# Credit scratch tensors, the accumulator-scaling semaphore and the store wait of the weight-splitting loop

A Trainium2 kernel in raw Bass, reviewed for correctness before it was run.

## The reference

~~~python
import numpy as np
import jax
import jax.numpy as jnp
def _softmax(x, axis=-1):
    return jax.nn.softmax(x, axis=axis)
def _gelu(x):
    return jax.nn.gelu(x, approximate=True)
def _silu(x):
    return jax.nn.silu(x)
def _sigmoid(x):
    return jax.nn.sigmoid(x)
def _layernorm(x, axis=-1, eps=1e-05):
    m = jnp.mean(x, axis=axis, keepdims=True)
    v = jnp.var(x, axis=axis, keepdims=True)
    return (x - m) / jnp.sqrt(v + eps)
def _scatter_add(tgt, idx, src, axis=0):
    return tgt.at[idx].add(src)
def _segment_sum(src, seg, n):
    return jax.ops.segment_sum(src, seg, n)
kernel_name = 'mk_adj_ffn_d1_adj_r2_54eb05'
def setup_inputs(seed: int=0):
    np.random.seed(seed)
    _w = jnp.asarray
    def _rec_inputs():
        import jax
        import jax.numpy as jnp
        _gk = jax.random.key(seed)
        x = -0.000929 + 1 * jax.random.normal(jax.random.fold_in(_gk, 1), (1354, 256), jnp.float32)
        _a = jax.random.bernoulli(jax.random.fold_in(_gk, 2), 0.00590842, (1354, 1354))
        _af = _a.astype(jnp.float32)
        _af = _af * jax.random.uniform(jax.random.fold_in(_gk, 3), (1354, 1354), jnp.float32, 0.05, 5.22011)
        adj = _af
        return (x, adj)
    x, adj = _rec_inputs()
    def _L0_gnn_setup():
        import jax, jax.numpy as jnp
        import numpy as np
        N = 1024
        HID = 256
        H = 8
        key = jax.random.key(seed)
        ks = jax.random.split(key, 8)
        x = jax.random.normal(ks[0], (N, HID), dtype=jnp.float32)
        sp = jax.random.normal(ks[1], (N, N), dtype=jnp.float32)
        zero_mask = jax.random.uniform(ks[2], (N, N)) < 0.2
        spatial_encoding = jnp.where(zero_mask, 0.0, sp)
        edge_encoding = jax.random.normal(ks[3], (N, N), dtype=jnp.float32)
        s = 1.0 / np.sqrt(HID)
        Wq = jax.random.normal(ks[4], (HID, HID * H), dtype=jnp.float32) * s
        Wk = jax.random.normal(ks[5], (HID, HID * H), dtype=jnp.float32) * s
        Wv = jax.random.normal(ks[6], (HID, HID * H), dtype=jnp.float32) * s
        Wout = jax.random.normal(ks[7], (HID * H, HID), dtype=jnp.float32) * (1.0 / np.sqrt(HID * H))
        return {'x': x, 'spatial_encoding': spatial_encoding, 'edge_encoding': edge_encoding, 'Wq': Wq, 'Wk': Wk, 'Wv': Wv, 'Wout': Wout}
    _L0_gnn_all = _L0_gnn_setup()
    _L0_gnn_in = {k: v for k, v in _L0_gnn_all.items() if k in ('Wq', 'Wk', 'Wv', 'Wout')}
    del _L0_gnn_all
    def _L0_ffn_setup():
        import jax, jax.numpy as jnp
        import numpy as np
        D_MODEL = 256
        D_FF = 1024
        NUM_EXPERTS = 8
        TOP_K = 2
        key = jax.random.key(seed)
        ks = jax.random.split(key, 7)
        B, S = (4, 1024)
        x = jax.random.normal(ks[0], (B, S, D_MODEL), dtype=jnp.float32)
        Wg = jax.random.normal(ks[1], (D_MODEL, NUM_EXPERTS), dtype=jnp.float32) * (1.0 / np.sqrt(D_MODEL))
        bg = jnp.zeros((NUM_EXPERTS,), dtype=jnp.float32)
        W1 = jax.random.normal(ks[2], (NUM_EXPERTS, D_MODEL, D_FF), dtype=jnp.float32) * (1.0 / np.sqrt(D_MODEL))
        b1 = jnp.zeros((NUM_EXPERTS, D_FF), dtype=jnp.float32)
        W2 = jax.random.normal(ks[3], (NUM_EXPERTS, D_FF, D_MODEL), dtype=jnp.float32) * (1.0 / np.sqrt(D_FF))
        b2 = jnp.zeros((NUM_EXPERTS, D_MODEL), dtype=jnp.float32)
        return {'x': x, 'Wg': Wg, 'bg': bg, 'W1': W1, 'b1': b1, 'W2': W2, 'b2': b2}
    _L0_ffn_all = _L0_ffn_setup()
    _L0_ffn_in = {k: v for k, v in _L0_ffn_all.items() if k in ('Wg', 'bg', 'W1', 'b1', 'W2', 'b2')}
    del _L0_ffn_all
    return {'x': x, 'adj': adj, 'L0_gnn_Wq': _L0_gnn_in['Wq'], 'L0_gnn_Wk': _L0_gnn_in['Wk'], 'L0_gnn_Wv': _L0_gnn_in['Wv'], 'L0_gnn_Wout': _L0_gnn_in['Wout'], 'L0_ffn_Wg': _L0_ffn_in['Wg'], 'L0_ffn_bg': _L0_ffn_in['bg'], 'L0_ffn_W1': _L0_ffn_in['W1'], 'L0_ffn_b1': _L0_ffn_in['b1'], 'L0_ffn_W2': _L0_ffn_in['W2'], 'L0_ffn_b2': _L0_ffn_in['b2']}
def reference(x, adj, L0_gnn_Wq, L0_gnn_Wk, L0_gnn_Wv, L0_gnn_Wout, L0_ffn_Wg, L0_ffn_bg, L0_ffn_W1, L0_ffn_b1, L0_ffn_W2, L0_ffn_b2):
    import jax
    import jax.numpy as jnp
    def _L0_gnn_ref(x, spatial_encoding, edge_encoding, Wq, Wk, Wv, Wout):
        import jax, jax.numpy as jnp
        import numpy as np
        N = 1024
        HID = 256
        H = 8
        n, d = x.shape
        h = Wq.shape[1] // d
        scale = d ** (-0.5)
        q = (x @ Wq).reshape(h, n, d)
        k = (x @ Wk).reshape(h, n, d)
        v = (x @ Wv).reshape(h, n, d)
        a = jnp.einsum('hnd,hmd->hnm', q, k) * scale
        a = a + spatial_encoding + edge_encoding
        mask = spatial_encoding == 0.0
        a = jnp.where(mask, -1000000.0, a)
        a = jax.nn.softmax(a, axis=-1)
        a = jnp.where(mask, 0.0, a)
        out = jnp.einsum('hnm,hmd->hnd', a, v)
        out = out.transpose(1, 0, 2).reshape(n, h * d)
        return out @ Wout
    def _L0_ffn_ref(x, Wg, bg, W1, b1, W2, b2):
        import jax, jax.numpy as jnp
        import numpy as np
        D_MODEL = 256
        D_FF = 1024
        NUM_EXPERTS = 8
        TOP_K = 2
        B, S, D = x.shape
        x_flat = x.reshape(-1, D)
        gate_logits = x_flat @ Wg + bg
        gate_logits = gate_logits - jnp.max(gate_logits, axis=-1, keepdims=True)
        gate_top_k, gate_idx = jax.lax.top_k(gate_logits, TOP_K)
        gate_scores = jax.nn.softmax(gate_top_k, axis=-1)
        h = jax.nn.gelu(jnp.einsum('td,edf->etf', x_flat, W1) + b1[:, None, :], approximate=False)
        expert_out = jnp.einsum('etf,efd->etd', h, W2) + b2[:, None, :]
        expert_out = jnp.transpose(expert_out, (1, 0, 2))
        topk_out = jnp.take_along_axis(expert_out, gate_idx[:, :, None], axis=1)
        moe_out = jnp.sum(topk_out * gate_scores[:, :, None], axis=1)
        return moe_out.reshape(B, S, D) + x
    x = x + _L0_gnn_ref(_layernorm(x, axis=-1), adj, adj, L0_gnn_Wq, L0_gnn_Wk, L0_gnn_Wv, L0_gnn_Wout)
    x = x + _L0_ffn_ref(_layernorm(x, axis=-1)[None], L0_ffn_Wg, L0_ffn_bg, L0_ffn_W1, L0_ffn_b1, L0_ffn_W2, L0_ffn_b2)[0]
    return x
_drawn_inputs = setup_inputs
def setup_inputs(seed=0):
    import zlib
    import numpy as np
    out = dict(_drawn_inputs(seed))
    spreads = {'L0_ffn_bg': (0.0, 0.1), 'L0_ffn_b1': (0.0, 0.354), 'L0_ffn_b2': (0.0, 0.1)}
    factors = {}
    for name, (base, spread) in spreads.items():
        noise = np.random.default_rng([zlib.crc32(name.encode()), seed]).standard_normal(out[name].shape)
        drawn = base * np.exp(spread * noise) if base else spread * noise
        out[name] = jnp.asarray(drawn.astype(out[name].dtype))
    for name, factor in factors.items():
        out[name] = (out[name] * factor).astype(out[name].dtype)
    return out
~~~

## The kernel before

This version passed the check below.

Parts that the change does not touch are left out, as marked.

~~~python
from contextlib import ExitStack
import concourse.bass as bass
from concourse import mybir
ALU = mybir.AluOpType
ACT = mybir.ActivationFunctionType
AX = mybir.AxisListType
F32 = mybir.dt.float32
F16 = mybir.dt.float16
I32 = mybir.dt.int32
U32 = mybir.dt.uint32
P = 128
N = 1354
D = 256
H = 8
E = 8
FF = 1024
DT = D // P
FT = FF // P
T = (N + P - 1) // P
TAIL = N - (T - 1) * P
TP = T // 2
NP = T * P
BLOCKS = (2 * N + E * (P - 1)) // P
WIN = N // 8 + 2
PAD = 16
QW = PAD + NP
CH = [(0, 512), (512, 512), (1024, N - 1024)]
PG = [(0, 4), (4, 4), (8, T - 8)]
GROUPS = 15
EPS = 1e-5
S_X = 2.0 ** 8
S_W = 2.0 ** 9
S_Q = 2.0 ** 5
S_V = 2.0 ** 8
S_P = 2.0 ** 12
S_H = 2.0 ** 6
S_LOGIT = S_Q * S_Q * 16.0
S_ACC = S_P * S_V
MASKED = -1.0e6 * S_LOGIT
# ... lines 40 to 46 left out
        return view if dt == F16 else view.bitcast(dt)
def build(nc, x, adj, Wq, Wk, Wv, Wout, Wg, bg, W1, b1, W2, b2, out, w_split, xs, ys):
    with ExitStack() as ctx:
        def sb(name, shape, dt):
            return ctx.enter_context(nc.sbuf_tensor(name, shape, dt))
        def sem(name):
            return ctx.enter_context(nc.semaphore(name))
        ARENA = 198528 // 2
        arena = sb("arena", [P, ARENA], F16)
        acc = sb("acc", [P, T, D], F32)
        ident = sb("ident", [P, P], F32)
        ident16 = sb("ident16", [P, P], F16)
        wscale = sb("wscale", [P, 1], F32)
        zero = sb("zero", [P, 1], F32)
        b1T = sb("b1T", [P, E * FT], F32)
        sums = sb("sums", [P, T], F32)
        rowmax = sb("rowmax", [P, T], F32)
        chunkmax = sb("chunkmax", [P, 4], F32)
        shift = sb("shift", [P, 1], F32)
        recip = sb("recip", [P, 1], F32)
        norm = sb("norm", [P, 1], F32)
        stats = sb("stats", [P, T, 6], F32)
        meanvar = sb("meanvar", [P, T, 2], F32)
        std = sb("std", [P, T], F32)
        rstd = sb("rstd", [P, T], F32)
        m = Map(arena)
        wqkv = [m.take(2 * DT * H * D, F16).rearrange("p (s f n) -> p s f n", s=2, f=DT) for _ in range(3)]
        wv_s, wk_s, wq_s = wqkv
        xnT = m.take(2 * DT * NP, F16).rearrange("p (s f n) -> p s f n", s=2, f=DT)
        vT = m.take(2 * DT * QW, F16).rearrange("p (s f n) -> p s f n", s=2, f=DT)
        kT = m.take(2 * DT * QW, F16).rearrange("p (s f n) -> p s f n", s=2, f=DT)
        at_q = m.at
        qT = m.take(2 * DT * QW, F16).rearrange("p (s f n) -> p s f n", s=2, f=DT)
        m2 = Map(arena)
        m2.at = at_q
# ... lines 82 to 134 left out
        jb_f = f.take(BLOCKS, F32)
        jcmp = f.take(BLOCKS * E, F32).rearrange("p (j e) -> p j e", e=E)
        jexp = f.take(BLOCKS, F32)
        block_expert = f.take(BLOCKS, I32)
        tri = f.take(P, F32)
        ones = f.take(P, F32)
        assert f.at <= 2 * ARENA, f.at
        g = Map(arena)
        back = g.take(2 * T * D, F32).rearrange("p (k t d) -> p k t d", k=2, d=D)
        xb16 = f_xb.rearrange("p (j n) -> p j n", n=2 * D)
        ynT = xb.rearrange("p j d -> p (j d)")[:, 0:DT * NP].rearrange("p (f n) -> p f n", f=DT)
        ps = ctx.enter_context(nc.psum_tensor("ps", [P, 8, 512], F32))
        flat = ps[:, :, :].rearrange("p b n -> p (b n)")
        S_BANK, T_BANK, O_BANK = 0, 3, 6
        xt_bank = ps[:, 0, 0:D].bitcast(F16)
        X_BANK, H_BANK, Y_BANK = 0, 1, 3
        names = """consts_ready x_tail_zero x_loaded b1_loaded stats_done meanvar_done var_done std_done rstd_done
            xn_ready xT_done xT_hi xT_lo acc_scaled b1_done b1_ready w_loaded0 w_loaded1 w_loaded2 w_hi w_lo
            masks_made masks_scaled masks_ready pads_ready prob_zero xs_zeroed
            wo_free wo_loaded wo_hi wo_ready proj_done proj_hi proj_lo
            qk_done logits_done chunkmax_done rowmax_ready shift_ready exp_done t_done p_hi p_lo av_done recip_ready norm_ready acc_done
            stage_free piece_loaded0 piece_loaded1 piece_hi piece_scaled piece_split piece_stored
            x1_ready stats2_done meanvar2_done var2_done std2_done rstd2_done yn_ready base_ready ynT_done ynT_ready ynsp_hi ynsp_lo
            gate_in gate_done glog_ready top8_ready idx_ready idxf_ready gap_ready expgap_ready den_ready gate1_ready
            gate_ready onehot_ready chosen_sum chosen_ready rank_done countsi_ready padi_ready padf_ready ends_ready
            base_e_ready slot_e_ready pick_ready slotf_ready slot_ready jcmp_ready jexp_ready jmin_ready block_expert_ready route_consts
            b2_loaded scattered experts_ready ex_T ex_x ex_h gelu_done ex_h_hi ex_h_lo ex_o ys_ready
            ys_stored mix1 out_ready out_stored""".split()
        s = {n: sem(n) for n in names}
        expert_loaded = [sem(f"expert_loaded{e}") for e in range(E)]
        XB = [(0, 1), (1, BLOCKS)]
        xb_in = [sem(f"xb_in{k}") for k in range(len(XB))]
        gathered = [sem(f"gathered{t}") for t in range(T)]
        def head_start(h):
            return 169 * h + h // 4, PAD - (2 * h - 8 * (h // 4))
        assert N // 8 == 169 and N % 8 == 2
        PAIR = [0, 2, 4]
# ... lines 172 to 188 left out
        ADJ = [(0, 1), (1, 5), (5, T - 1), (T - 1, T)]
# ... lines 190 to 192 left out
        def _(sp):
            sp.wait_ge(s["x_tail_zero"], 1)
            sp.dma_start(acc[:, 0:T - 1, :], x[0:(T - 1) * P, :].rearrange("(t p) d -> p t d", p=P)).then_inc(s["x_loaded"], 16)
            sp.dma_start(acc[0:TAIL, T - 1, :], x[(T - 1) * P:N, :]).then_inc(s["x_loaded"], 16)
            sp.dma_start(b1rows, b1.rearrange("e (f p) -> (e f) p", p=P)).then_inc(s["b1_loaded"], 16)
            c = 0
            for w in (Wv, Wk, Wq):
                for ft in range(DT):
                    for half in range(2):
                        if c >= 3:
                            sp.wait_ge(s["w_lo"], c - 2)
                        sp.dma_start(stage[:, c % 3, :], w[ft * P:(ft + 1) * P, half * 1024:(half + 1) * 1024]
                                     ).then_inc(s[f"w_loaded{c % 3}"], 16)
# ... lines 206 to 210 left out
                             prob[:, 0:k * D].bitcast(F16).rearrange("p (j d) -> p j d", d=2 * D)).then_inc(s["xs_zeroed"], 16)
            with sp.Fori(0, H) as h:
                sp.wait_ge(s["wo_free"], h + 1)
                sp.dma_start(wo_in, Wout[bass.ds(h * D, D), :].rearrange("(f p) n -> p f n", p=P)).then_inc(s["wo_loaded"], 16)
                for q in range(4):
                    sp.wait_ge(s["stage_free"], h * 4 + q + 1)
                    if q < 2:
                        src = W1r[bass.ds(h * D + q * P, P), :]
                        dst = stage[:, q % 2, :]
                    else:
                        src = W2r[bass.ds(h * FF + (q - 2) * 512, 512), :].rearrange("(f p) n -> p f n", p=P)
                        dst = stage[:, q % 2, :].rearrange("p (f n) -> p f n", n=D)
                    sp.dma_start(dst, src).then_inc(s[f"piece_loaded{q % 2}"], 16)
            sp.wait_ge(s["piece_stored"], 16 * 4 * E)
            sp.wait_ge(s["proj_done"], GROUPS * H)
            for e in range(E):
                if e == 4:
                    sp.wait_ge(s["acc_done"], T * H)
                    sp.dma_start(wg_sb, Wg.rearrange("(f p) e -> p f e", p=P)).then_inc(s["gate_in"], 16)
                    sp.dma_start(bgbc, bg.partition_broadcast(P)).then_inc(s["gate_in"], 16)
                    sp.dma_start(b2bc, b2.partition_broadcast(P)).then_inc(s["b2_loaded"], 16)
                if e == E - 1:
                    sp.wait_ge(s["scattered"], 16 * 2 * T)
                sp.dma_start(we[:, e, :].rearrange("p (k n) -> p k n", k=4), w_split[e * P:(e + 1) * P, :, :]).then_inc(expert_loaded[e], 16)
            for e in range(E):
                sp.wait_ge(expert_loaded[e], 16)
                sp.sem_inc(s["experts_ready"], 1)
            with sp.Fori(0, BLOCKS) as j:
                sp.wait_ge(s["ys_ready"], j + 1)
                sp.dma_start(ys[bass.ds(j * P, P), :], xb[:, bass.ds(j, 1), :].rearrange("p j d -> p (j d)")).then_inc(s["ys_stored"], 16)
            with sp.Fori(0, T - 1) as t:
                sp.wait_ge(s["out_ready"], t + 1)
                sp.dma_start(out[bass.ds(t * P, P), :], acc[:, bass.ds(t, 1), :].rearrange("p t d -> p (t d)")).then_inc(s["out_stored"], 16)
            sp.wait_ge(s["out_ready"], T)
            sp.dma_start(out[(T - 1) * P:N, :], acc[0:TAIL, T - 1, :]).then_inc(s["out_stored"], 16)
            sp.wait_ge(s["out_stored"], 16 * T)
        @block.gpsimd
        def _(pool):
            gp = nc.gpsimd
            gp.memset(ident[:], 0.0).then_inc(s["consts_ready"], 1)
            pool.wait_ge(s["consts_ready"], 1)
            gp.affine_select(out=ident[:], in_=ident[:], compare_op=ALU.not_equal, fill=1.0, base=0,
                             pattern=[[-1, P]], channel_multiplier=1).then_inc(s["consts_ready"], 1)
            pool.wait_ge(s["consts_ready"], 2)
            gp.tensor_scalar(ident16[:], ident[:], 1.0, None, ALU.mult).then_inc(s["consts_ready"], 1)
            gp.memset(wscale[:], S_W).then_inc(s["consts_ready"], 1)
            gp.memset(zero[:], 0.0).then_inc(s["consts_ready"], 1)
            gp.memset(prob, 0.0).then_inc(s["prob_zero"], 1)
            gp.memset(bias[:, T - 1, :], 0.0).then_inc(s["masks_made"], 1)
            for k, (a, b) in enumerate(ADJ):
                if k < len(ADJ) - 1:
                    gp.dma_start(bias[:, a:b, :], adj[a * P:b * P, :].rearrange("(t p) n -> p t n", p=P)).then_inc(adj_in[k], 16)
                else:
                    pool.wait_ge(s["masks_made"], 1)
                    gp.dma_start(bias[0:TAIL, a, :], adj[a * P:N, :]).then_inc(adj_in[k], 16)
            pool.wait_ge(s["w_lo"], 12)
            for k, (a, b) in enumerate(ADJ):
                pool.wait_ge(adj_in[k], 16)
                for t in range(a, b):
                    row = bias[:, t, :]
                    gp.tensor_scalar(masked, row, 0.0, MASKED, ALU.is_equal, ALU.mult).then_inc(s["masks_made"], 1)
                    pool.wait_ge(s["masks_made"], t + 2)
                    gp.tensor_scalar(row, row, 2.0 * S_LOGIT, None, ALU.mult).then_inc(s["masks_scaled"], 1)
                    pool.wait_ge(s["masks_scaled"], t + 1)
                    gp.tensor_tensor(row, row, masked, ALU.add).then_inc(s["masks_ready"], 1)
                    pool.wait_ge(s["masks_ready"], t + 1)
            pool.wait_ge(s["consts_ready"], 5)
            gp.memset(chunkmax[:, 3:4], 0.0).then_inc(s["stage_free"], 2)
            with pool.Fori(0, E) as e:
                for q in range(4):
                    n = e * 4 + q
                    src = stage[:, q % 2, :]
                    pool.wait_ge(s[f"piece_loaded{q % 2}"], 32 * e + 16 * (q // 2) + 16)
                    gp.tensor_tensor(src, src, wscale[:].to_broadcast([P, 1024]), ALU.mult).then_inc(s["piece_scaled"], 1)
                    pool.wait_ge(s["piece_scaled"], n + 1)
                    pool.wait_ge(s["piece_stored"], 16 * n)
                    gp.tensor_tensor(split_out[:, 0, :], src, zero[:].to_broadcast([P, 1024]), ALU.add).then_inc(s["piece_hi"], 1)
                    pool.wait_ge(s["piece_hi"], n + 1)
                    gp.tensor_tensor(split_out[:, 1, :], src, split_out[:, 0, :], ALU.subtract).then_inc(s["stage_free"], 1)
                    pool.wait_ge(s["stage_free"], n + 3)
                    a, c = 2 * (q // 2), (q % 2) * 1024
                    dst = w_split[bass.ds(e * P, P), a:a + 2, c:c + 1024]
                    gp.dma_start(dst, split_out).then_inc(s["piece_stored"], 16)
            pool.wait_ge(s["acc_done"], T * H)
            pool.wait_ge(s["piece_stored"], 16 * 4 * E)
            gp.memset(chosen, 0.0).then_inc(s["route_consts"], 1)
            gp.memset(rowok, 1.0).then_inc(s["route_consts"], 1)
            gp.memset(tri, 1.0).then_inc(s["route_consts"], 1)
            gp.memset(ones, 1.0).then_inc(s["route_consts"], 1)
            gp.memset(onesr, 1.0).then_inc(s["route_consts"], 1)
            gp.iota(iota_i, pattern=[[1, E]], base=0, channel_multiplier=0).then_inc(s["route_consts"], 1)
            gp.iota(jb_i, pattern=[[P, BLOCKS]], base=0, channel_multiplier=0).then_inc(s["route_consts"], 1)
            pool.wait_ge(s["route_consts"], 7)
            gp.affine_select(out=rowok, in_=rowok, compare_op=ALU.is_ge, fill=0.0, base=N - 1,
                             pattern=[[-P, T + 1], [0, E]], channel_multiplier=-1).then_inc(s["route_consts"], 1)
            gp.affine_select(out=tri, in_=tri, compare_op=ALU.is_ge, fill=0.0, base=-1,
                             pattern=[[1, P]], channel_multiplier=-1).then_inc(s["route_consts"], 1)
            pool.wait_ge(s["xs_zeroed"], 16 * ((BLOCKS + 4) // 5))
            pool.wait_ge(s["slot_ready"], 1)
            pool.wait_ge(s["ynsp_lo"], 1)
            for k in range(2):
                for t in range(T):
                    rows = P if t < T - 1 else TAIL
                    gp.indirect_dma_start(xs[:, :], bass.IndirectOffsetOnAxis(ap=slot[0:rows, k, t:t + 1], axis=0),
                                          ynsp[0:rows, t, :, :].rearrange("p s d -> p (s d)"), None).then_inc(s["scattered"], 16)
            pool.wait_ge(s["scattered"], 16 * 2 * T)
            pool.wait_ge(s["ynT_done"], TP + 1)
            pool.wait_ge(s["gate_done"], 1)
            for k, (a, b) in enumerate(XB):
                gp.dma_start(xb16[:, a:b, :], xs[a * P:b * P, :].rearrange("(j p) d -> p j d", p=P)).then_inc(xb_in[k], 16)
            pool.wait_ge(s["ys_stored"], 16 * BLOCKS)
            pool.wait_ge(s["ex_o"], BLOCKS)
            for t in range(T):
                for k in range(2):
                    rows = P if t < T - 1 else TAIL
                    gp.indirect_dma_start(back[0:rows, k, t, :], None, ys[:, :],
                                          bass.IndirectOffsetOnAxis(ap=slot[0:rows, k, t:t + 1], axis=0)).then_inc(gathered[t], 16)
        @block.scalar
        def _(act):
            A = nc.scalar
# ... lines 331 to 334 left out
            for k in range(TP + 1):
                w = 2 * P if k < TP else P
                act.wait_ge(s["xT_done"], k + 1)
                copy(xnT[:, 0, :, 2 * P * k:2 * P * k + w], ps[:, k, 0:2 * w].rearrange("p (f n) -> p f n", f=DT), S_X
                     ).then_inc(s["xT_hi"], 1)
            for c in range(12):
                act.wait_ge(s[f"w_loaded{c % 3}"], 16 * (c // 3 + 1))
                copy(wqkv[c // 4][:, 0, (c // 2) % 2, (c % 2) * 1024:(c % 2 + 1) * 1024], stage[:, c % 3, :], S_W).then_inc(s["w_hi"], 1)
            def probs(h, t):
                i = h * T + t
# ... lines 345 to 376 left out
            with act.Fori(0, BLOCKS) as j:
                e = A.value_load(block_expert[0:1, bass.ds(j, 1)], min_val=0, max_val=E - 1)
                for ft in range(FT):
                    if ft % 4 == 0:
                        act.wait_ge(s["ex_h"], 2 * j + ft // 4 + 1)
                        act.wait_ge(s["ex_h_lo"], 2 * j + ft // 4 + 1)
                    last = A.activation(hid[:, ft * P:(ft + 1) * P], flat[:, 512 * H_BANK + ft * P:512 * H_BANK + (ft + 1) * P],
                                        ACT.Gelu, bias=b1T[:, bass.ds(e * FT + ft, 1)], scale=1.0 / (S_X * S_W))
# ... lines 385 to 387 left out
        def _(dve):
            V = nc.vector
            def layernorm(tag, dst, eps_sem):
                with dve.Fori(0, T) as t:
                    V.bn_stats(sl(stats, t), sl(acc, t)).then_inc(s["stats%s_done" % tag], 1)
                dve.wait_ge(s["stats%s_done" % tag], T)
                for t in range(T):
                    V.bn_aggr(meanvar[:, t, :], stats[:, t, :]).then_inc(s["meanvar%s_done" % tag], 1)
                dve.wait_ge(s["meanvar%s_done" % tag], T)
                V.tensor_scalar(std[:], meanvar[:, :, 1], EPS, None, ALU.add).then_inc(s["var%s_done" % tag], 1)
                dve.wait_ge(s["std%s_done" % tag], 1)
                V.reciprocal(rstd[:], std[:]).then_inc(s["rstd%s_done" % tag], 1)
                dve.wait_ge(s["rstd%s_done" % tag], 1)
                with dve.Fori(0, T) as t:
                    mean = meanvar[:, bass.ds(t, 1), 0:1].rearrange("p t k -> p (t k)")
                    V.tensor_scalar(sl(dst, t), sl(acc, t), mean, col(rstd, t), ALU.subtract, ALU.mult).then_inc(eps_sem, 1)
            V.memset(acc[:, T - 1, :], 0.0).then_inc(s["x_tail_zero"], 1)
            dve.wait_ge(s["x_loaded"], 32)
            layernorm("", xn, s["xn_ready"])
            dve.wait_ge(s["xn_ready"], T)
            V.tensor_scalar(acc[:, :, :], acc[:, :, :], S_ACC, None, ALU.mult).then_inc(s["acc_scaled"], 1)
            for k in range(TP + 1):
                w = 2 * P if k < TP else P
                dve.wait_ge(s["xT_hi"], k + 1)
                V.scalar_tensor_tensor(xnT[:, 1, :, 2 * P * k:2 * P * k + w], ps[:, k, 0:2 * w].rearrange("p (f n) -> p f n", f=DT),
                                       S_X, xnT[:, 0, :, 2 * P * k:2 * P * k + w], ALU.mult, ALU.subtract).then_inc(s["xT_lo"], 1)
            dve.wait_ge(s["b1_done"], 1)
            V.tensor_copy(b1T[:], ps[:, 6, 0:E * FT]).then_inc(s["b1_ready"], 1)
            V.memset(qT[:, :, :, PAD + N - 8:QW], 0.0).then_inc(s["pads_ready"], 1)
            V.memset(vT[:, :, :, PAD + N - 8:QW], 0.0).then_inc(s["pads_ready"], 1)
            for c in range(12):
                w = wqkv[c // 4][:, :, (c // 2) % 2, (c % 2) * 1024:(c % 2 + 1) * 1024]
                dve.wait_ge(s["w_hi"], c + 1)
                last = V.scalar_tensor_tensor(w[:, 1, :], stage[:, c % 3, :], S_W, w[:, 0, :], ALU.mult, ALU.subtract)
                last.then_inc(s["w_lo"], 1)
            V.memset(chunkmax[:, 2:3], 0.0).then_inc(s["wo_free"], 1)
            def row_logits(h, t, c):
                i = h * T + t
                c0, w = CH[c]
                dve.wait_ge(s["qk_done"], 3 * i + c + 1)
                if c == 0:
                    dve.wait_ge(s["masks_ready"], t + 1)
                V.tensor_tensor(logits[:, c0:c0 + w], ps[:, S_BANK + c, 0:w],
                                bias[:, bass.ds(t, 1), c0:c0 + w].rearrange("p t n -> p (t n)"), ALU.add).then_inc(s["logits_done"], 1)
            def row_max(h, t, c):
                c0, w = CH[c]
                dve.wait_ge(s["logits_done"], 3 * (h * T + t) + c + 1)
                V.tensor_reduce(chunkmax[:, c:c + 1], logits[:, c0:c0 + w], AX.X, ALU.max).then_inc(s["chunkmax_done"], 1)
            def row_shift(h, t):
                i = h * T + t
                dve.wait_ge(s["chunkmax_done"], 3 * i + 3)
                V.tensor_reduce(col(rowmax, t), chunkmax[:, 0:3], AX.X, ALU.max).then_inc(s["rowmax_ready"], 1)
                dve.wait_ge(s["rowmax_ready"], i + 1)
                V.tensor_scalar(shift[:], col(rowmax, t), -1.0 / S_LOGIT, None, ALU.mult).then_inc(s["shift_ready"], 1)
            def probs_lo(i, g_):
                c0, k = PG[g_]
                dve.wait_ge(s["p_hi"], 3 * i + g_ + 1)
                V.scalar_tensor_tensor(probT[:, 1, c0 * P:(c0 + k) * P], ps[:, T_BANK + g_, 0:k * P], S_P,
                                       probT[:, 0, c0 * P:(c0 + k) * P], ALU.mult, ALU.subtract).then_inc(s["p_lo"], 1)
            def gather_rows(h, t):
                i = h * T + t
                V.reciprocal(recip[:], col(sums, t)).then_inc(s["recip_ready"], 1)
                dve.wait_ge(s["recip_ready"], i + 1)
                V.scalar_tensor_tensor(norm[:], col(rowmax, t), 0.5 * MASKED, recip[:], ALU.is_gt, ALU.mult).then_inc(s["norm_ready"], 1)
                dve.wait_ge(s["norm_ready"], i + 1)
                dve.wait_ge(s["av_done"], i + 1)
                V.scalar_tensor_tensor(sl(acc, t), ps[:, O_BANK, 0:D], norm[:], sl(acc, t), ALU.mult, ALU.add).then_inc(s["acc_done"], 1)
            with dve.Fori(0, H) as h:
                _, c0 = head_start(h)
                dve.wait_ge(s["wo_hi"], h + 1)
                V.scalar_tensor_tensor(wo_s[:, 1, :, :], wo_in, S_W, wo_s[:, 0, :, :], ALU.mult, ALU.subtract).then_inc(s["wo_free"], 1)
                for k in range(GROUPS):
                    dve.wait_ge(s["proj_hi"], GROUPS * h + k + 1)
                    hi, src, scale = group_io(k, 0, c0)
                    lo, _, _ = group_io(k, 1, c0)
                    V.scalar_tensor_tensor(lo, src, scale, hi, ALU.mult, ALU.subtract).then_inc(s["proj_lo"], 1)
                for c in range(3):
                    row_logits(h, 0, c)
                    row_max(h, 0, c)
                row_shift(h, 0)
                with dve.Fori(0, T - 1) as t:
                    i = h * T + t
                    dve.wait_ge(s["exp_done"], i + 1)
                    row_logits(h, t + 1, 0)
                    row_logits(h, t + 1, 1)
                    row_max(h, t + 1, 0)
                    row_max(h, t + 1, 1)
                    for g_ in range(3):
                        probs_lo(i, g_)
                    row_logits(h, t + 1, 2)
                    row_max(h, t + 1, 2)
                    row_shift(h, t + 1)
                    gather_rows(h, t)
                for g_ in range(3):
                    probs_lo(h * T + T - 1, g_)
                gather_rows(h, T - 1)
            dve.wait_ge(s["acc_done"], T * H)
            dve.wait_ge(s["acc_scaled"], 1)
            V.tensor_scalar(acc[:, :, :], acc[:, :, :], 1.0 / S_ACC, None, ALU.mult).then_inc(s["x1_ready"], 1)
            dve.wait_ge(s["x1_ready"], 1)
            layernorm("2", yn, s["yn_ready"])
            dve.wait_ge(s["yn_ready"], T)
            V.tensor_tensor(acc[:, :, :], acc[:, :, :], yn, ALU.add).then_inc(s["base_ready"], 1)
            V.tensor_scalar(ynsp[:, :, 0, :], yn, S_X, None, ALU.mult).then_inc(s["ynsp_hi"], 1)
            dve.wait_ge(s["ynsp_hi"], 1)
            V.scalar_tensor_tensor(ynsp[:, :, 1, :], yn, S_X, ynsp[:, :, 0, :], ALU.mult, ALU.subtract).then_inc(s["ynsp_lo"], 1)
            dve.wait_ge(s["gate_in"], 32)
            dve.wait_ge(s["gate_done"], 1)
            V.tensor_tensor(glog, ps[:, 6, 0:T * E].rearrange("p (t e) -> p t e", e=E),
                            bgbc.unsqueeze(1).to_broadcast([P, T, E]), ALU.add).then_inc(s["glog_ready"], 1)
            dve.wait_ge(s["glog_ready"], 1)
            for t in range(T):
                V.max(top8[:, t, :], glog[:, t, :]).then_inc(s["top8_ready"], 1)
            dve.wait_ge(s["top8_ready"], T)
            V.tensor_tensor(gap, top8[:, :, 1], top8[:, :, 0], ALU.subtract).then_inc(s["gap_ready"], 1)
# ... lines 503 to 515 left out
            dve.wait_ge(s["chosen_sum"], 1)
            V.tensor_tensor(chosen, chosen, rowok, ALU.mult).then_inc(s["chosen_ready"], 1)
            dve.wait_ge(s["expgap_ready"], 1)
            V.tensor_scalar(den, expgap, 1.0, None, ALU.add).then_inc(s["den_ready"], 1)
            dve.wait_ge(s["den_ready"], 1)
            V.reciprocal(gate[:, 0, :], den).then_inc(s["gate1_ready"], 1)
            dve.wait_ge(s["gate1_ready"], 1)
            V.tensor_tensor(gate[:, 1, :], expgap, gate[:, 0, :], ALU.mult).then_inc(s["gate_ready"], 1)
            rank = ps[:, 7, 0:(T + 1) * E].rearrange("p (t e) -> p t e", e=E)
            dve.wait_ge(s["rank_done"], 1)
            V.tensor_scalar(countsi, rank[:, T, :], float(P - 1), None, ALU.add).then_inc(s["countsi_ready"], 1)
            dve.wait_ge(s["countsi_ready"], 1)
            V.tensor_scalar(padi, countsi, -P, None, ALU.bitwise_and).then_inc(s["padi_ready"], 1)
            dve.wait_ge(s["padi_ready"], 1)
            V.tensor_copy(padf, padi).then_inc(s["padf_ready"], 1)
            dve.wait_ge(s["padf_ready"], 1)
            V.tensor_tensor_scan(ends, onesr, padf, 0.0, ALU.mult, ALU.add).then_inc(s["ends_ready"], 1)
            dve.wait_ge(s["ends_ready"], 1)
            V.tensor_tensor(base, ends, padf, ALU.subtract).then_inc(s["base_e_ready"], 1)
# ... lines 535 to 537 left out
            for k, one in enumerate((one1, one2)):
                V.tensor_tensor(pick, one, slot_e, ALU.mult).then_inc(s["pick_ready"], 1)
                dve.wait_ge(s["pick_ready"], k + 1)
                V.tensor_reduce(slotf[:, k, :], pick, AX.X, ALU.add).then_inc(s["slotf_ready"], 1)
# ... lines 542 to 547 left out
            dve.wait_ge(s["jexp_ready"], 1)
            V.tensor_scalar(block_expert[0:1, :], jexp[0:1, :], float(E - 1), None, ALU.min).then_inc(s["block_expert_ready"], 1)
            dve.wait_ge(s["block_expert_ready"], 1)
            def x_parts(j):
                dve.wait_ge(s["ex_T"], j + 1)
                V.tensor_copy(xT.rearrange("p s f n -> p (s f n)"), xt_bank).then_inc(s["ex_x"], 1)
            def h_parts(j):
                for half in range(2):
                    src = hid[:, 512 * half:512 * (half + 1)]
                    hi, lo = (hT[:, k, 4 * half:4 * half + 4, :].rearrange("p f n -> p (f n)") for k in range(2))
                    dve.wait_ge(s["gelu_done"], 2 * j + half + 1)
                    V.tensor_scalar(hi, src, S_H, None, ALU.mult).then_inc(s["ex_h_hi"], 1)
                    dve.wait_ge(s["ex_h_hi"], 2 * j + half + 1)
                    V.scalar_tensor_tensor(lo, src, S_H, hi, ALU.mult, ALU.subtract).then_inc(s["ex_h_lo"], 1)
            def y_rows(j):
                e = V.value_load(block_expert[0:1, bass.ds(j, 1)], min_val=0, max_val=E - 1)
                dve.wait_ge(s["ex_o"], j + 1)
                V.scalar_tensor_tensor(sl(xb, j), ps[:, Y_BANK, 0:D], 1.0 / (S_H * S_W), sl(b2bc, e),
                                       ALU.mult, ALU.add).then_inc(s["ys_ready"], 1)
            V.memset(chunkmax[:, 0:1], 0.0).then_inc(s["ex_h_lo"], 2)
            dve.wait_ge(s["b2_loaded"], 16)
            x_parts(0)
            x_parts(1)
            h_parts(0)
            with dve.Fori(1, BLOCKS - 1) as j:
                x_parts(j + 1)
                y_rows(j - 1)
                h_parts(j)
            y_rows(BLOCKS - 2)
            h_parts(BLOCKS - 1)
            y_rows(BLOCKS - 1)
            for t in range(T):
                rows = P if t < T - 1 else TAIL
                dve.wait_ge(gathered[t], 32)
                V.scalar_tensor_tensor(acc[0:rows, t, :], back[0:rows, 0, t, :], gate[0:rows, 0, t:t + 1], acc[0:rows, t, :],
                                       ALU.mult, ALU.add).then_inc(s["mix1"], 1)
                dve.wait_ge(s["mix1"], t + 1)
                V.scalar_tensor_tensor(acc[0:rows, t, :], back[0:rows, 1, t, :], gate[0:rows, 1, t:t + 1], acc[0:rows, t, :],
                                       ALU.mult, ALU.add).then_inc(s["out_ready"], 1)
        @block.tensor
        def _(pe):
            M = nc.tensor
# ... lines 590 to 602 left out
            pe.wait_ge(s["consts_ready"], 3)
            transposed(xn, s["xn_ready"], s["xT_done"])
            pe.wait_ge(s["b1_loaded"], 16)
            M.transpose(ps[:, 6, 0:E * FT], b1rows, ident[0:E * FT, 0:E * FT]).then_inc(s["b1_done"], 1)
            def project(h, k, w, dst_dt, half, t0):
                if k >= 3:
# ... lines 609 to 628 left out
                if not first:
                    pe.wait_ge(s["logits_done"], 3 * (h * T + t) + c - 2)
                at = t * P + PAD
                for ft in range(DT):
                    last = three(ps[:, S_BANK + c, 0:w], lambda a: qT[:, a, ft, bass.ds(at, P)] if not first else qT[:, a, ft, PAD:PAD + P],
                                 lambda b: kT[:, b, ft, PAD + c0:PAD + c0 + w], ft == 0, ft == DT - 1)
                last.then_inc(s["qk_done"], 1)
            def transposes(h, t, g_):
                i = h * T + t
                if g_ == 0:
                    pe.wait_ge(s["exp_done"], i + 1)
                c0, n = PG[g_]
                for j in range(n):
                    last = M.transpose(ps[:, T_BANK + g_, j * P:(j + 1) * P], prob[:, (c0 + j) * P:(c0 + j + 1) * P], ident[:])
                last.then_inc(s["t_done"], 1)
            def attend(h, t):
                i = h * T + t
                pe.wait_ge(s["acc_done"], i)
                for g_, (c0, n) in enumerate(PG):
                    pe.wait_ge(s["p_lo"], 3 * i + g_ + 1)
                    for c in range(c0, c0 + n):
                        k = P if c < T - 1 else TAIL
                        last = three(ps[:, O_BANK, 0:D], lambda a: probT[0:k, a, c * P:(c + 1) * P],
                                     lambda b: vo[0:k, b, c, :], c == 0, c == T - 1)
                last.then_inc(s["av_done"], 1)
            pe.wait_ge(s["xT_lo"], TP + 1)
            pe.wait_ge(s["b1_ready"], 1)
            pe.wait_ge(s["pads_ready"], 2)
            with pe.Fori(0, H) as h:
                t0, _ = head_start(h)
                for n, w in ((0, wv_s), (4, wk_s)):
                    pe.wait_ge(s["w_lo"], n + 4)
                    for k in range(4):
                        project(h, n + k, w, k // 2, k % 2, t0)
                pe.wait_ge(s["wo_free"], h + 2)
                for k in range(8, 11):
                    project_out(h, k)
                pe.wait_ge(s["w_lo"], 12)
                for k in range(4):
                    project(h, 11 + k, wq_s, k // 2, k % 2, t0)
                pe.wait_ge(s["proj_lo"], GROUPS * h + GROUPS)
                for c in range(3):
                    scores(h, 0, c, first=True)
                with pe.Fori(0, T - 1) as t:
                    scores(h, t + 1, 0)
                    scores(h, t + 1, 1)
                    for g_ in range(3):
                        transposes(h, t, g_)
                    scores(h, t + 1, 2)
                    attend(h, t)
                for g_ in range(3):
                    transposes(h, T - 1, g_)
                attend(h, T - 1)
            pe.wait_ge(s["acc_done"], T * H)
            transposed(yn, s["yn_ready"], s["ynT_done"])
            pe.wait_ge(s["gate_in"], 32)
            pe.wait_ge(s["ynT_ready"], TP + 1)
            for t in range(T):
                for ft in range(DT):
                    last = M.matmul(ps[:, 6, t * E:(t + 1) * E], ynT[:, ft, t * P:(t + 1) * P], wg_sb[:, ft, :],
                                    start=ft == 0, stop=ft == DT - 1)
            last.then_inc(s["gate_done"], 1)
            pe.wait_ge(s["route_consts"], 9)
            pe.wait_ge(s["chosen_ready"], 1)
            rank = ps[:, 7, 0:(T + 1) * E].rearrange("p (t e) -> p t e", e=E)
            M.matmul(rank, ones, chosen[:, T:T + 1, :].to_broadcast([P, T + 1, E]), start=True, stop=False)
            for t in range(T):
                M.matmul(rank[:, t + 1:T + 1, :], ones, chosen[:, t:t + 1, :].to_broadcast([P, T - t, E]),
                         start=False, stop=False, skip_group_check=True)
            last = M.matmul(rank, tri, chosen, start=False, stop=True)
            last.then_inc(s["rank_done"], 1)
# ... lines 700 to 718 left out
            def block_O(j, e):
                if not isinstance(j, int) or j > 0:
                    pe.wait_ge(s["ys_ready"], j)
                for ft in range(FT):
                    if ft % 4 == 0:
                        pe.wait_ge(s["ex_h_lo"], 2 * j + ft // 4 + 3)
                    last = three(ps[:, Y_BANK, 0:D], lambda a: hT[:, a, ft, :],
                                 lambda b: w2_s[b][:, bass.ds(e, 1), ft, :].rearrange("p e n -> p (e n)"), ft == 0, ft == FT - 1)
# ... lines 727 to 743 left out
_INS = ["x", "adj", "L0_gnn_Wq", "L0_gnn_Wk", "L0_gnn_Wv", "L0_gnn_Wout", "L0_ffn_Wg", "L0_ffn_bg",
        "L0_ffn_W1", "L0_ffn_b1", "L0_ffn_W2", "L0_ffn_b2"]
def kernel(**inputs):
# ... lines 747 to 752 left out
    for name in _INS:
        a = _np.ascontiguousarray(inputs[name])
        arrays[f"in_{name}_dram"] = a
        args.append(nc.dram_tensor(f"in_{name}_dram", a.shape, _mybir.dt.from_np(a.dtype), kind="ExternalInput").ap())
    args.append(nc.dram_tensor("out_0_dram", (N, D), F32, kind="ExternalOutput").ap())
    args.append(nc.dram_tensor("w_split_dram", (E * P, 4, 2048), F16, kind="Internal").ap())
    args.append(nc.dram_tensor("xs_dram", (BLOCKS * P, 2 * D), F16, kind="Internal").ap())
    args.append(nc.dram_tensor("ys_dram", (BLOCKS * P, D), F32, kind="Internal").ap())
# ... lines 761 to 764 left out
~~~

## The change

The change tidies the synchronisation of a fused attention and mixture-of-experts kernel. The small memsets that only hand out initial semaphore credits get scratch tensors of their own, `pool_credit` and `dve_credit`, so `chunkmax` holds only the three chunk maxima. The scaling of `acc` becomes the first count of `acc_done`, which drops `acc_scaled` and makes the first attention output wait for the scaled residual. In the weight-splitting loop, GpSimd waits for each store directly after issuing it, not in the next trip.

~~~diff
--- before.py
+++ after.py
@@ -60,9 +60,11 @@
         zero = sb("zero", [P, 1], F32)
         b1T = sb("b1T", [P, E * FT], F32)
         sums = sb("sums", [P, T], F32)
         rowmax = sb("rowmax", [P, T], F32)
-        chunkmax = sb("chunkmax", [P, 4], F32)
+        chunkmax = sb("chunkmax", [P, 3], F32)
+        pool_credit = sb("pool_credit", [P, 1], F32)
+        dve_credit = sb("dve_credit", [P, 2], F32)
         shift = sb("shift", [P, 1], F32)
         recip = sb("recip", [P, 1], F32)
         norm = sb("norm", [P, 1], F32)
         stats = sb("stats", [P, T, 6], F32)
@@ -148,9 +150,9 @@
         S_BANK, T_BANK, O_BANK = 0, 3, 6
         xt_bank = ps[:, 0, 0:D].bitcast(F16)
         X_BANK, H_BANK, Y_BANK = 0, 1, 3
         names = """consts_ready x_tail_zero x_loaded b1_loaded stats_done meanvar_done var_done std_done rstd_done
-            xn_ready xT_done xT_hi xT_lo acc_scaled b1_done b1_ready w_loaded0 w_loaded1 w_loaded2 w_hi w_lo
+            xn_ready xT_done xT_hi xT_lo b1_done b1_ready w_loaded0 w_loaded1 w_loaded2 w_hi w_lo
             masks_made masks_scaled masks_ready pads_ready prob_zero xs_zeroed
             wo_free wo_loaded wo_hi wo_ready proj_done proj_hi proj_lo
             qk_done logits_done chunkmax_done rowmax_ready shift_ready exp_done t_done p_hi p_lo av_done recip_ready norm_ready acc_done
             stage_free piece_loaded0 piece_loaded1 piece_hi piece_scaled piece_split piece_stored
@@ -224,9 +226,9 @@
             sp.wait_ge(s["piece_stored"], 16 * 4 * E)
             sp.wait_ge(s["proj_done"], GROUPS * H)
             for e in range(E):
                 if e == 4:
-                    sp.wait_ge(s["acc_done"], T * H)
+                    sp.wait_ge(s["acc_done"], T * H + 1)
                     sp.dma_start(wg_sb, Wg.rearrange("(f p) e -> p f e", p=P)).then_inc(s["gate_in"], 16)
                     sp.dma_start(bgbc, bg.partition_broadcast(P)).then_inc(s["gate_in"], 16)
                     sp.dma_start(b2bc, b2.partition_broadcast(P)).then_inc(s["b2_loaded"], 16)
                 if e == E - 1:
@@ -274,25 +276,25 @@
                     pool.wait_ge(s["masks_scaled"], t + 1)
                     gp.tensor_tensor(row, row, masked, ALU.add).then_inc(s["masks_ready"], 1)
                     pool.wait_ge(s["masks_ready"], t + 1)
             pool.wait_ge(s["consts_ready"], 5)
-            gp.memset(chunkmax[:, 3:4], 0.0).then_inc(s["stage_free"], 2)
+            gp.memset(pool_credit[:], 0.0).then_inc(s["stage_free"], 2)
             with pool.Fori(0, E) as e:
                 for q in range(4):
                     n = e * 4 + q
                     src = stage[:, q % 2, :]
                     pool.wait_ge(s[f"piece_loaded{q % 2}"], 32 * e + 16 * (q // 2) + 16)
                     gp.tensor_tensor(src, src, wscale[:].to_broadcast([P, 1024]), ALU.mult).then_inc(s["piece_scaled"], 1)
                     pool.wait_ge(s["piece_scaled"], n + 1)
-                    pool.wait_ge(s["piece_stored"], 16 * n)
                     gp.tensor_tensor(split_out[:, 0, :], src, zero[:].to_broadcast([P, 1024]), ALU.add).then_inc(s["piece_hi"], 1)
                     pool.wait_ge(s["piece_hi"], n + 1)
                     gp.tensor_tensor(split_out[:, 1, :], src, split_out[:, 0, :], ALU.subtract).then_inc(s["stage_free"], 1)
                     pool.wait_ge(s["stage_free"], n + 3)
                     a, c = 2 * (q // 2), (q % 2) * 1024
                     dst = w_split[bass.ds(e * P, P), a:a + 2, c:c + 1024]
                     gp.dma_start(dst, split_out).then_inc(s["piece_stored"], 16)
-            pool.wait_ge(s["acc_done"], T * H)
+                    pool.wait_ge(s["piece_stored"], 16 * n + 16)
+            pool.wait_ge(s["acc_done"], T * H + 1)
             pool.wait_ge(s["piece_stored"], 16 * 4 * E)
             gp.memset(chosen, 0.0).then_inc(s["route_consts"], 1)
             gp.memset(rowok, 1.0).then_inc(s["route_consts"], 1)
             gp.memset(tri, 1.0).then_inc(s["route_consts"], 1)
@@ -404,9 +406,9 @@
             V.memset(acc[:, T - 1, :], 0.0).then_inc(s["x_tail_zero"], 1)
             dve.wait_ge(s["x_loaded"], 32)
             layernorm("", xn, s["xn_ready"])
             dve.wait_ge(s["xn_ready"], T)
-            V.tensor_scalar(acc[:, :, :], acc[:, :, :], S_ACC, None, ALU.mult).then_inc(s["acc_scaled"], 1)
+            V.tensor_scalar(acc[:, :, :], acc[:, :, :], S_ACC, None, ALU.mult).then_inc(s["acc_done"], 1)
             for k in range(TP + 1):
                 w = 2 * P if k < TP else P
                 dve.wait_ge(s["xT_hi"], k + 1)
                 V.scalar_tensor_tensor(xnT[:, 1, :, 2 * P * k:2 * P * k + w], ps[:, k, 0:2 * w].rearrange("p (f n) -> p f n", f=DT),
@@ -419,9 +421,9 @@
                 w = wqkv[c // 4][:, :, (c // 2) % 2, (c % 2) * 1024:(c % 2 + 1) * 1024]
                 dve.wait_ge(s["w_hi"], c + 1)
                 last = V.scalar_tensor_tensor(w[:, 1, :], stage[:, c % 3, :], S_W, w[:, 0, :], ALU.mult, ALU.subtract)
                 last.then_inc(s["w_lo"], 1)
-            V.memset(chunkmax[:, 2:3], 0.0).then_inc(s["wo_free"], 1)
+            V.memset(dve_credit[:, 0:1], 0.0).then_inc(s["wo_free"], 1)
             def row_logits(h, t, c):
                 i = h * T + t
                 c0, w = CH[c]
                 dve.wait_ge(s["qk_done"], 3 * i + c + 1)
@@ -480,10 +482,9 @@
                     gather_rows(h, t)
                 for g_ in range(3):
                     probs_lo(h * T + T - 1, g_)
                 gather_rows(h, T - 1)
-            dve.wait_ge(s["acc_done"], T * H)
-            dve.wait_ge(s["acc_scaled"], 1)
+            dve.wait_ge(s["acc_done"], T * H + 1)
             V.tensor_scalar(acc[:, :, :], acc[:, :, :], 1.0 / S_ACC, None, ALU.mult).then_inc(s["x1_ready"], 1)
             dve.wait_ge(s["x1_ready"], 1)
             layernorm("2", yn, s["yn_ready"])
             dve.wait_ge(s["yn_ready"], T)
@@ -563,9 +564,9 @@
                 e = V.value_load(block_expert[0:1, bass.ds(j, 1)], min_val=0, max_val=E - 1)
                 dve.wait_ge(s["ex_o"], j + 1)
                 V.scalar_tensor_tensor(sl(xb, j), ps[:, Y_BANK, 0:D], 1.0 / (S_H * S_W), sl(b2bc, e),
                                        ALU.mult, ALU.add).then_inc(s["ys_ready"], 1)
-            V.memset(chunkmax[:, 0:1], 0.0).then_inc(s["ex_h_lo"], 2)
+            V.memset(dve_credit[:, 1:2], 0.0).then_inc(s["ex_h_lo"], 2)
             dve.wait_ge(s["b2_loaded"], 16)
             x_parts(0)
             x_parts(1)
             h_parts(0)
@@ -642,9 +643,9 @@
                     last = M.transpose(ps[:, T_BANK + g_, j * P:(j + 1) * P], prob[:, (c0 + j) * P:(c0 + j + 1) * P], ident[:])
                 last.then_inc(s["t_done"], 1)
             def attend(h, t):
                 i = h * T + t
-                pe.wait_ge(s["acc_done"], i)
+                pe.wait_ge(s["acc_done"], i + 1)
                 for g_, (c0, n) in enumerate(PG):
                     pe.wait_ge(s["p_lo"], 3 * i + g_ + 1)
                     for c in range(c0, c0 + n):
                         k = P if c < T - 1 else TAIL
@@ -678,9 +679,9 @@
                     attend(h, t)
                 for g_ in range(3):
                     transposes(h, T - 1, g_)
                 attend(h, T - 1)
-            pe.wait_ge(s["acc_done"], T * H)
+            pe.wait_ge(s["acc_done"], T * H + 1)
             transposed(yn, s["yn_ready"], s["ynT_done"])
             pe.wait_ge(s["gate_in"], 32)
             pe.wait_ge(s["ynT_ready"], TP + 1)
             for t in range(T):
~~~

## The check

The check is the build for the chip, then a run in the instruction-level simulator with its race detector on. The run must end, and the outputs must be finite and agree with the reference within bounds. The ways it can end:

A. it passes
B. a data race: two accesses to the same memory (SBUF, PSUM or DRAM) that nothing orders, a PSUM bank conflict among them
C. a semaphore race: a wait that different increments can meet, or an increment or clear that is not ordered with a wait and can change what the wait sees
D. deadlock or hang: instructions wait on each other for ever, whether the build finds the cycle, the simulator stops, or the run times out
E. NaN or inf turns up in an output or on the way
F. wrong values: finite, but they differ from the reference by more than the check allows
G. a read of memory that was never written or still holds another tile's data, or an access out of bounds
H. the build refuses the kernel: no space, an operand or instruction that the hardware rules do not allow, or a check of the builder such as low-precision accumulation
I. the chip stops the program with an error

## The review, before the run

**`acc_done`, the riskiest edit.** All visible increments come from the Vector engine, in program order. The scaling of `acc` gives 1, and each `gather_rows` adds 1, so the final value is T*H + 1 = 11*8 + 1 = 89.

`attend(h, t)` overwrites `O_BANK`, so every gather before row i must have read that bank. After gather i-1 the count is 1 + i, and the new wait is `pe.wait_ge(s["acc_done"], i + 1)`, which is exact. Leaving it at `i` would have let row i overwrite a bank still being read.

For i = 0 the wait asks for 1, which the scaling supplies. The scaling needs only `xn_ready`, well upstream of any attention work, so no cycle forms. At i = 87 the wait is 88, met by gather 86.

The four terminal waits (SP at `e == 4`, GpSimd before `route_consts`, Vector before unscaling, TensorE before `transposed(yn, ...)`) all read `T * H + 1`. Any of them left at 88 would have passed one gather early.

**`acc` itself.** The late `acc_scaled` wait is gone. The order is now scaling, `acc_done` 1, `attend(0, 0)`, `av_done` 1, then the first gather's read of `acc`. This matters because the Trainium skill's VectorE page says same-engine order alone does not make a read-after-write safe. The unscaling still waits for 89.

**`split_out` and `piece_stored`.** Trip n formerly waited for 16*n before writing `split_out`. It now ends with `pool.wait_ge(s["piece_stored"], 16 * n + 16)`, directly after the DMA that supplies those 16. Trip n+1 therefore begins with n+1 stores landed, the same guarantee reached earlier.

Trip 0 needed no wait, since its old value was 0. Only one store is in flight at a time, so the full count cannot be filled by another DMA. GpSimd waits on a DMA it has already issued, so the wait cannot deadlock. The last trip reaches 16*32 = 512, which equals `16 * 4 * E`. The cost is some overlap between a store and the next piece's scaling.

**`stage_free`.** The `pool_credit` memset gives 2 and each piece gives 1. Trip n waits for n + 3, while SP waits for `h * 4 + q + 1`. Both are unchanged. The credit memset still follows `w_lo` 12 and the last `masks_ready` wait, so the stage slots are free.

**`wo_free` and `ex_h_lo`.** The credits stay at 1 and 2, from the same places in the Vector stream. SP's `h + 1`, TensorE's `h + 2` and `block_O`'s `2 * j + ft // 4 + 3` still match.

**`chunkmax`.** `row_max` writes columns 0 to 2, and `row_shift` reads `chunkmax[:, 0:3]` after `3 * i + 3` increments. Column 3 had only GpSimd's memset as a visible user. No uninitialised read appears, and no visible slice exceeds three columns. Nobody reads the credit tensors, and the two `dve_credit` columns are disjoint.

**Space.** Visible SBUF use was about 211,380 bytes per partition and grows by 8, or by some 64 if tensors are padded to 32 bytes. The SBUF page of the Trainium skill puts usable space at about 208 KiB, 212,992 bytes. The new tensors hold fp32 and need only 4-byte starts.

**PSUM and numerics.** No bank assignment, scale factor, dtype or arithmetic changes. The `O_BANK` handoff is the only PSUM ordering touched, and it keeps its exact count.

**Least trusted.** Some lines are not shown, notably the scalar engine's attention loop and TensorE's `project`. A wait there on `acc_done` with the old offset would be one gather short, and a leftover `s["acc_scaled"]` would fail at build. The visible protocol gives neither a reason to exist: TensorE's in-order work plus `p_lo`, `t_done`, `proj_done`, `proj_lo` and `logits_done` already order the `probT`, `vo` and bank reuse. Every visible use was updated consistently.

Chances: A 93%, B 2.5%, C 1%, D 1%, E 0.3%, F 0.5%, G 0.5%, H 1%, I 0.2%.

Forecast: A.

## The result

The version passed the check.

## An earlier try

An earlier version of this change failed with a data race:

~~~text
RaceCondition: Single-core race (core 0)
WRITE(chunkmax) without proper synchronization with prior op READ(chunkmax) which is DVE instruction #205, but this WRITE is only synchronized with DVE instructions through #58.
Prior Instruction I-1371 : DVE TensorReduce out=[dt.float32@rowmax_set:R[DVE_tmp_1374][[11, 128], [1, 1]]] in=[dt.float32@chunkmax_set:[[4, 128], [1, 3]]] op=AluOpType.max axis=AxisListType.X  update:S[rowmax_ready]++1
Current Instruction I-313 :  PL Memset out=[dt.float32@chunkmax_set+2:[[4, 128], [1, 1]]] mode=Const constant=0  update:S[piece_stored]+=16
~~~

From that version to this one:

~~~diff
--- before.py
+++ after.py
@@ -55,19 +55,21 @@
         arena = sb("arena", [P, ARENA], F16)
         acc = sb("acc", [P, T, D], F32)
         ident = sb("ident", [P, P], F32)
         ident16 = sb("ident16", [P, P], F16)
         wscale = sb("wscale", [P, 1], F32)
         zero = sb("zero", [P, 1], F32)
         b1T = sb("b1T", [P, E * FT], F32)
         sums = sb("sums", [P, T], F32)
         rowmax = sb("rowmax", [P, T], F32)
-        chunkmax = sb("chunkmax", [P, 4], F32)
+        chunkmax = sb("chunkmax", [P, 3], F32)
+        pool_credit = sb("pool_credit", [P, 1], F32)
+        dve_credit = sb("dve_credit", [P, 2], F32)
         shift = sb("shift", [P, 1], F32)
         recip = sb("recip", [P, 1], F32)
         norm = sb("norm", [P, 1], F32)
         stats = sb("stats", [P, T, 6], F32)
         meanvar = sb("meanvar", [P, T, 2], F32)
         std = sb("std", [P, T], F32)
         rstd = sb("rstd", [P, T], F32)
         m = Map(arena)
         wqkv = [m.take(2 * DT * H * D, F16).rearrange("p (s f n) -> p s f n", s=2, f=DT) for _ in range(3)]
@@ -215,19 +217,19 @@
                 for q in range(4):
                     sp.wait_ge(s["stage_free"], h * 4 + q + 1)
                     if q < 2:
                         src = W1r[bass.ds(h * D + q * P, P), :]
                         dst = stage[:, q % 2, :]
                     else:
                         src = W2r[bass.ds(h * FF + (q - 2) * 512, 512), :].rearrange("(f p) n -> p f n", p=P)
                         dst = stage[:, q % 2, :].rearrange("p (f n) -> p f n", n=D)
                     sp.dma_start(dst, src).then_inc(s[f"piece_loaded{q % 2}"], 16)
-            sp.wait_ge(s["piece_stored"], 16 * (4 * E + 1))
+            sp.wait_ge(s["piece_stored"], 16 * 4 * E)
             sp.wait_ge(s["proj_done"], GROUPS * H)
             for e in range(E):
                 if e == 4:
                     sp.wait_ge(s["acc_done"], T * H + 1)
                     sp.dma_start(wg_sb, Wg.rearrange("(f p) e -> p f e", p=P)).then_inc(s["gate_in"], 16)
                     sp.dma_start(bgbc, bg.partition_broadcast(P)).then_inc(s["gate_in"], 16)
                     sp.dma_start(b2bc, b2.partition_broadcast(P)).then_inc(s["b2_loaded"], 16)
                 if e == E - 1:
                     sp.wait_ge(s["scattered"], 16 * 2 * T)
@@ -269,37 +271,36 @@
                 for t in range(a, b):
                     row = bias[:, t, :]
                     gp.tensor_scalar(masked, row, 0.0, MASKED, ALU.is_equal, ALU.mult).then_inc(s["masks_made"], 1)
                     pool.wait_ge(s["masks_made"], t + 2)
                     gp.tensor_scalar(row, row, 2.0 * S_LOGIT, None, ALU.mult).then_inc(s["masks_scaled"], 1)
                     pool.wait_ge(s["masks_scaled"], t + 1)
                     gp.tensor_tensor(row, row, masked, ALU.add).then_inc(s["masks_ready"], 1)
                     pool.wait_ge(s["masks_ready"], t + 1)
             pool.wait_ge(s["consts_ready"], 5)
-            gp.memset(chunkmax[:, 2:3], 0.0).then_inc(s["piece_stored"], 16)
-            gp.memset(chunkmax[:, 3:4], 0.0).then_inc(s["stage_free"], 2)
+            gp.memset(pool_credit[:], 0.0).then_inc(s["stage_free"], 2)
             with pool.Fori(0, E) as e:
                 for q in range(4):
                     n = e * 4 + q
                     src = stage[:, q % 2, :]
                     pool.wait_ge(s[f"piece_loaded{q % 2}"], 32 * e + 16 * (q // 2) + 16)
                     gp.tensor_tensor(src, src, wscale[:].to_broadcast([P, 1024]), ALU.mult).then_inc(s["piece_scaled"], 1)
                     pool.wait_ge(s["piece_scaled"], n + 1)
-                    pool.wait_ge(s["piece_stored"], 16 * n + 16)
                     gp.tensor_tensor(split_out[:, 0, :], src, zero[:].to_broadcast([P, 1024]), ALU.add).then_inc(s["piece_hi"], 1)
                     pool.wait_ge(s["piece_hi"], n + 1)
                     gp.tensor_tensor(split_out[:, 1, :], src, split_out[:, 0, :], ALU.subtract).then_inc(s["stage_free"], 1)
                     pool.wait_ge(s["stage_free"], n + 3)
                     a, c = 2 * (q // 2), (q % 2) * 1024
                     dst = w_split[bass.ds(e * P, P), a:a + 2, c:c + 1024]
                     gp.dma_start(dst, split_out).then_inc(s["piece_stored"], 16)
+                    pool.wait_ge(s["piece_stored"], 16 * n + 16)
             pool.wait_ge(s["acc_done"], T * H + 1)
-            pool.wait_ge(s["piece_stored"], 16 * (4 * E + 1))
+            pool.wait_ge(s["piece_stored"], 16 * 4 * E)
             gp.memset(chosen, 0.0).then_inc(s["route_consts"], 1)
             gp.memset(rowok, 1.0).then_inc(s["route_consts"], 1)
             gp.memset(tri, 1.0).then_inc(s["route_consts"], 1)
             gp.memset(ones, 1.0).then_inc(s["route_consts"], 1)
             gp.memset(onesr, 1.0).then_inc(s["route_consts"], 1)
             gp.iota(iota_i, pattern=[[1, E]], base=0, channel_multiplier=0).then_inc(s["route_consts"], 1)
             gp.iota(jb_i, pattern=[[P, BLOCKS]], base=0, channel_multiplier=0).then_inc(s["route_consts"], 1)
             pool.wait_ge(s["route_consts"], 7)
             gp.affine_select(out=rowok, in_=rowok, compare_op=ALU.is_ge, fill=0.0, base=N - 1,
@@ -415,19 +416,19 @@
             dve.wait_ge(s["b1_done"], 1)
             V.tensor_copy(b1T[:], ps[:, 6, 0:E * FT]).then_inc(s["b1_ready"], 1)
             V.memset(qT[:, :, :, PAD + N - 8:QW], 0.0).then_inc(s["pads_ready"], 1)
             V.memset(vT[:, :, :, PAD + N - 8:QW], 0.0).then_inc(s["pads_ready"], 1)
             for c in range(12):
                 w = wqkv[c // 4][:, :, (c // 2) % 2, (c % 2) * 1024:(c % 2 + 1) * 1024]
                 dve.wait_ge(s["w_hi"], c + 1)
                 last = V.scalar_tensor_tensor(w[:, 1, :], stage[:, c % 3, :], S_W, w[:, 0, :], ALU.mult, ALU.subtract)
                 last.then_inc(s["w_lo"], 1)
-            V.memset(chunkmax[:, 2:3], 0.0).then_inc(s["wo_free"], 1)
+            V.memset(dve_credit[:, 0:1], 0.0).then_inc(s["wo_free"], 1)
             def row_logits(h, t, c):
                 i = h * T + t
                 c0, w = CH[c]
                 dve.wait_ge(s["qk_done"], 3 * i + c + 1)
                 if c == 0:
                     dve.wait_ge(s["masks_ready"], t + 1)
                 V.tensor_tensor(logits[:, c0:c0 + w], ps[:, S_BANK + c, 0:w],
                                 bias[:, bass.ds(t, 1), c0:c0 + w].rearrange("p t n -> p (t n)"), ALU.add).then_inc(s["logits_done"], 1)
             def row_max(h, t, c):
@@ -558,19 +559,19 @@
                     dve.wait_ge(s["gelu_done"], 2 * j + half + 1)
                     V.tensor_scalar(hi, src, S_H, None, ALU.mult).then_inc(s["ex_h_hi"], 1)
                     dve.wait_ge(s["ex_h_hi"], 2 * j + half + 1)
                     V.scalar_tensor_tensor(lo, src, S_H, hi, ALU.mult, ALU.subtract).then_inc(s["ex_h_lo"], 1)
             def y_rows(j):
                 e = V.value_load(block_expert[0:1, bass.ds(j, 1)], min_val=0, max_val=E - 1)
                 dve.wait_ge(s["ex_o"], j + 1)
                 V.scalar_tensor_tensor(sl(xb, j), ps[:, Y_BANK, 0:D], 1.0 / (S_H * S_W), sl(b2bc, e),
                                        ALU.mult, ALU.add).then_inc(s["ys_ready"], 1)
-            V.memset(chunkmax[:, 0:1], 0.0).then_inc(s["ex_h_lo"], 2)
+            V.memset(dve_credit[:, 1:2], 0.0).then_inc(s["ex_h_lo"], 2)
             dve.wait_ge(s["b2_loaded"], 16)
             x_parts(0)
             x_parts(1)
             h_parts(0)
             with dve.Fori(1, BLOCKS - 1) as j:
                 x_parts(j + 1)
                 y_rows(j - 1)
                 h_parts(j)
             y_rows(BLOCKS - 2)
~~~

## Which parts matter

Each of these was run through the same check:

- the change without its part at lines 228 to 278 (from `sp.wait_ge(s["acc_done"], T * H)`) of the kernel before: was refused by the build ("IndexError: slice (Some(3), Some(4), None) for dimension 1 is out of range [0, 3] for [128, 3] /   line 762, in kernel: build(nc, *args) /   line 249, in build: @block.gpsimd")

## Why

**The credit memsets.** The earlier try decides this part. There GpSimd ran `gp.memset(chunkmax[:, 2:3], 0.0)` to hand out 16 on `piece_stored`, while `row_shift` on the Vector engine read `chunkmax[:, 0:3]`. The only wait on a Vector semaphore in the visible GpSimd code before that memset is `pool.wait_ge(s["w_lo"], 12)`. From GpSimd, a row on the Vector engine waits directly only for `masks_ready` of `t + 1` in the visible code, so it may run rows while GpSimd is still building later masks. The tool said the write was ordered only through Vector instruction #58, against a read at #205.

In the passing version that memset is gone, and `gp.memset(pool_credit[:], 0.0)` touches a tensor that no visible instruction reads. `chunkmax` is now written only by Vector instructions in the visible code. Its reuse across rows is ordered by `dve.wait_ge(s["rowmax_ready"], i + 1)`, which follows the reduce.

Separate tensors were not strictly needed against this race. The kernel before passed with GpSimd writing column 3 at the same point, and with Vector memsets on columns 2 and 0. What matters is that GpSimd, with no order against the row code, writes no byte that `row_max` writes or the row reduce reads.

**The narrower `chunkmax`.** With three columns, `chunkmax[:, 3:4]` no longer exists. The run without the part at lines 228 to 278 was refused with that slice "out of range [0, 3] for [128, 3]". Shrinking the tensor and moving the memset belong together.

**`piece_stored`.** No credit remains, so in the visible code only the stores raise it. Trip n ends with `pool.wait_ge(s["piece_stored"], 16 * n + 16)`, after its own DMA, so the next write of `split_out` follows a landed store. The total is 16 * 32 = 512, which equals both waits for `16 * 4 * E`.

Two slips were near, both not run. Keeping `16 * n + 16` above the first write of `split_out`, with no credit, would make trip 0 wait for 16 that only its own later DMA supplies. Keeping the earlier try's final `16 * (4 * E + 1)` would wait for 528 of 512.

**`acc_done`.** Scaling gives 1 and the 88 gathers give 88 more, all on the Vector engine in program order, so a count names one definite instruction. The final waits ask for 89. On the Vector side, a wait left at 88 would be met by the last gather but one, and the unscaling of `acc` could then meet the last gather's write; not run. `attend` waits for `i + 1`, met by gather i-1, or by the scaling when i is 0. TensorE waits for `xT_lo` before its loop, and those increments follow the scaling in Vector order, so the first count closes no cycle.

**What stays open.** The refused run also reverted SP's wait to `T * H`, but the build stopped before that wait could matter. No run tests any other `acc_done` offset alone. In `attend` the offset may have a backstop. `p_lo` of `3 * i + 1` comes from an instruction that follows gather i-1 in Vector order, so a stale `i` might have passed. For SP and GpSimd, the effect of 88 depends on the arena layout, which is left out.

## On a chip

A simulator pass says nothing of the time lost by waiting for each store directly after issuing it. The Trainium skill's DMA page gives a fixed cost of about 2 µs per GpSimd-issued DMA, mostly completion latency, and the loop issues 32 such stores; no chip run is shown.

## The review in hindsight

The forecast was right. The deciding steps were the count of `acc_done` to 89 with every visible wait moved along, the proof that the wait after the store gives `split_out` the same guarantee as before, and the line "Column 3 had only GpSimd's memset as a visible user", which covers the refused slice as well.

Two sentences claim more than the code supports. "Leaving it at `i` would have let row i overwrite a bank still being read" overlooks `pe.wait_ge(s["p_lo"], 3 * i + g_ + 1)` in the same function. `probs_lo` of row i stands after gather i-1 in the Vector stream, so that wait may already protect `O_BANK`.

The remark that the new order of scaling and first gather "matters" is weakened by the kernel before. It passed with no direct wait between the two, and TensorE's wait for `xT_lo` and the wait for `av_done` already lie between them.

The review noted that GpSimd's memset was the visible user of column 3 and that nobody reads the credit tensors, which is right. It did not spell out that a GpSimd credit memset on a column of the row reduce would race with the Vector engine, where the earlier try failed.

## What to carry to other kernels

A memset that exists only to raise a semaphore is still a write: check which engine issues it and whether its bytes lie inside a slice another engine reads or writes. When a credit is added or removed, recount the first trip, the per-trip wait and every final wait together. When a tensor is narrowed, look for every slice past the new width; here the builder refused the one left behind, which is no promise for every form of access.
